# A change to a kernel

A Trainium2 kernel in raw Bass. Each change is traced through the code before it is run; then its result is given, and at the end why.

## The inputs

From the reference program:

~~~python
kernel_name = 'mk_xattn_ffn_d2_seqx_r4_a6fc45'
~~~

The reference program's inputs, by name, type and shape:

~~~text
x: float32 [16, 112, 256]
ctx_1024: float32 [16, 375, 256]
mask_BxSxS2_bk1: bool [16, 112, 375]
L0_xattn_Wq: float32 [16, 256, 16]
L0_xattn_bq: float32 [16, 16]
L0_xattn_Wk: float32 [16, 256, 16]
L0_xattn_bk: float32 [16, 16]
L0_xattn_Wv: float32 [16, 256, 16]
L0_xattn_bv: float32 [16, 16]
L0_xattn_Wo: float32 [256, 256]
L0_xattn_bo: float32 [256]
L0_ffn_w1: float32 [8, 256, 128]
L0_ffn_b1: float32 [8, 128]
L0_ffn_w2: float32 [8, 128, 256]
L0_ffn_b2: float32 [8, 256]
L0_ffn_centroids: float32 [8, 256]
L0_ffn_w_route: float32 [8, 256]
L1_xattn_Wq: float32 [256, 256]
L1_xattn_Wk: float32 [256, 256]
L1_xattn_Wv: float32 [256, 256]
L1_xattn_gru_wih: float32 [768, 256]
L1_xattn_gru_whh: float32 [768, 256]
L1_xattn_gru_bih: float32 [768]
L1_xattn_gru_bhh: float32 [768]
L1_xattn_slot_norm_w: float32 [256]
L1_xattn_input_norm_w: float32 [256]
L1_ffn_scale: float32 [256]
L1_ffn_centroids: float32 [8, 256]
L1_ffn_up_w: float32 [8, 256, 1024]
L1_ffn_down_w: float32 [8, 512, 256]
~~~

## The kernel

This version passes the check below. Parts that the changes do not touch are left out, as marked.

~~~python
import struct
from contextlib import ExitStack
import concourse.bass as bass
from concourse import mybir
F32 = mybir.dt.float32
F32R = mybir.dt.float32r
BF16 = mybir.dt.bfloat16
U8 = mybir.dt.uint8
U32 = mybir.dt.uint32
I32 = mybir.dt.int32
ALU = mybir.AluOpType
ACT = mybir.ActivationFunctionType
AX = mybir.AxisListType
def top_parts(value, count):
    parts = []
    for _ in range(count):
        part, = struct.unpack("<f", struct.pack("<I", struct.unpack("<I", struct.pack("<f", value))[0] & 0xFFFF0000))
# ... lines 18 to 20 left out
B, S, D, KEYS = 16, 112, 256, 375
P = 128
DC = D // P
H, DK = 16, 16
HC = P // DK
KT = 3
KP = KEYS // KT
HP = 32
E0, F0 = 8, 128
# ... lines 30 to 34 left out
NORM_EPS = 1e-12
# ... lines 36 to 45 left out
def norm_roots(pool, sig, wait, apart, mv, half, tmp, mean, roots, at):
    var = mv[:, :, 1]
    pool.sem_inc(apart.sem, 1)
    pool.tensor_scalar(tmp[:, 0, :], var, LN_EPS, None, ALU.add).then_inc(sig.sem, 1)
    pool.wait_ge(*wait(1))
    pool.sem_inc(apart.sem, 1)
    pool.tensor_tensor(roots[:, 0, at], tmp[:, 0, :], half, ALU.pow).then_inc(sig.sem, 1)
# ... lines 53 to 60 left out
    pool.tensor_scalar(tmp[:, 3, :], tmp[:, 2, :], RMS_EPS, None, ALU.add).then_inc(sig.sem, 1)
    pool.wait_ge(*wait(5))
    pool.sem_inc(apart.sem, 1)
    pool.tensor_tensor(roots[:, 1, at], tmp[:, 3, :], half, ALU.pow).then_inc(sig.sem, 1)
    pool.sem_inc(apart.sem, 1)
    pool.tensor_copy(mean[:, at], mv[:, :, 0]).then_inc(sig.sem, 1)
def phase_1(nc, ctx, a, t):
    def sb(name, shape, dt=F32):
        return ctx.enter_context(nc.sbuf_tensor(name, shape, dt))
    def psum(name, shape):
        return ctx.enter_context(nc.psum_tensor(name, shape, F32))
    def sem(name):
        return ctx.enter_context(nc.semaphore(name))
    x_all, ident, xnT_all, gates_all = t["x_all"], t["ident"], t["xnT_all"], t["gates"]
# ... lines 75 to 81 stand in the diff
    wo = sb("wo", [P, DC, D])
    bq = sb("bq", [P, DC])
    bk = sb("bk", [P, DC])
    bv = sb("bv", [P, DC])
    bo = sb("bo", [1, D])
    bvb = sb("bvb", [P, DC, P])
    bvo = sb("bvo", [P, D])
    b2 = sb("b2", [E0, D])
    cent = sb("cent", [E0, D])
    csq = sb("csq", [E0, D])
    cn = sb("cn", [E0, 3])
    cr = sb("cr", [P, DC, 2 * E0])
# ... lines 94 to 96 left out
    mhalf = sb("mhalf", [P, 1])
    rows32 = sb("rows32", [P, HP])
    shift = sb("shift", [P, 1])
    shiftq = sb("shiftq", [P, S], BF16)
# ... lines 101 to 107 stand in the diff
    maskf = [sb(f"maskf{i}", [S, KEYS]) for i in range(2)]
    ks = [[sb(f"k_{part}{i}", [P, DC, KW], F32R) for part in ("hi", "lo")] for i in range(2)]
    v = [sb(f"v{i}", [KP, KT, H * HP]) for i in range(2)]
    qT = sb("qT", [P, DC, S])
    qm = [sb(f"qm{p}", [P, DC, S]) for p in range(2)]
    qs = [[[sb(f"q_{part}{p}{i}", [P, DC, S], F32R) for part in ("hi", "lo")] for p in range(2)] for i in range(2)]
    mx = [sb(f"mx{i}", [S, H]) for i in range(2)]
    nmax = [sb(f"nmax{i}", [S, H]) for i in range(2)]
    esum = [sb(f"esum{i}", [S, H]) for i in range(2)]
    eT = sb("eT", [KP, ETQ, 4, KT * S])
    st, mv, rstd = sb("st", [S, 6]), sb("mv", [S, 2]), sb("rstd", [S, 2])
    xn, xnT = sb("xn", [S, D]), sb("xnT", [P, DC, S])
    rec, recx = sb("rec", [S, H]), sb("recx", [S, H, DK])
# ... lines 121 to 127 left out
    ex = rows[:S, 0:RING * KEYS].rearrange("p (r m) -> p r m", r=RING)
    sm = cols[:S, 0:RING * KEYS].rearrange("p (r m) -> p r m", r=RING)
    ps = psum("ps", [P, 4, 512])
    pt = psum("pt", [P, 2, 512])
    pf = psum("pf", [P, 2, 512])
    NW, NS = 5, 6
    w_in, s_in, x_in, rest_in, w2_in = (sem(n) for n in ("w_in", "s_in", "x_in", "rest_in", "w2_in"))
    loaded = [sem("loaded0"), sem("loaded1")]
    made, su_d, su_p, su_pe = sem("made"), sem("su_d"), sem("su_p"), sem("su_pe")
# ... lines 137 to 141 left out
    scored, masked, negd, exped, turned = sem("scored"), sem("masked"), sem("negd"), sem("exped"), sem("turned")
    c_act, c_dve = sem("c_act"), sem("c_dve")
    pf_pe = sem("pf_pe")
    oT_up, recd, recx_up = sem("oT_up"), sem("recd"), sem("recx_up")
    oTn_up, xa_up, stat2, root2, xn2_up = sem("oTn_up"), sem("xa_up"), sem("stat2"), sem("root2"), sem("xn2_up")
# ... lines 147 to 163 stand in the diff
        return {"f0": (xnT_up, b + 1), "f1": (q_ev, b + 1), "K0": (k_up, 2 * b + 1), "K1": (k_up, 2 * b + 2),
                "V0": (v_up, 2 * b + 1), "V1": (v_up, 2 * b + 2), "A0": (oT_up, 2 * b + 1), "A1": (oT_up, 2 * b + 2),
                "t0": (oTn_up, b + 1), "t1": (xa_up, b + 1), "t2": (xnT2_up, b + 1), "t3": (lg_up, b + 1),
                "t4": (gT_up, b + 1), "t5": (xb_up, b + 1), "u0": (su_d, 4), "u1": (su_d, 5)}[kind]
    def bank(kind, b):
        return pf[:, AT[kind, b] % 2, :]
# ... lines 170 to 176 stand in the diff
        return k % 4 // 2 * HC + 2 * j + k % 2
    def is_batch(b):
        return 0 <= b < B
    def is_quad(k):
        return 0 <= k < NQ
    block = ctx.enter_context(nc.Block())
    @block.sync
    def _(sp):
# ... lines 185 to 197 left out
        for dst, src in ((cent[:], a["cent"]),
                         (cr[:, :, E0:2 * E0], a["w_routeT"].rearrange("(c p) e -> p c e", p=P)),
                         (wo[:], a["wo"].rearrange("(c p) n -> p c n", p=P)),
                         (bv[:], a["bv"]),
                         (bo[:], a["bo"].rearrange("(o n) -> o n", o=1)),
                         (b2[:], a["b2"])):
            sp.dma_start(dst, src).then_inc(s_in, 16)
# ... lines 205 to 216 left out
    def _(pe):
# ... lines 218 to 222 left out
        def score(k):
# ... lines 224 to 228 left out
            if k:
                pe.wait_ge(masked, 4 * k)
# ... lines 231 to 233 left out
            for n, (x, y) in enumerate(passes):
                for j in range(4):
                    at = slice(j * HP, (j + 1) * HP)
                    m = pe.matmul(ps[:S, j, 0:KW], qs[par][p][x][at, c, :], ks[par][y][at, c, :],
# ... lines 238 to 240 left out
        def turn(k, j):
            i = 4 * k + j
            pe.wait_ge(exped, i + 1)
            if i >= 2:
                pe.wait_ge(*copied((i - 2) // 4, (i - 2) % 4))
            for kt in range(KT):
                m = pe.transpose(pt[:KP, j % 2, kt * S:(kt + 1) * S], ex[:, i % RING, kt * KP:(kt + 1) * KP], ident[:S, :S])
            m.then_inc(turned, 1)
        def turn_x(b):
            out = begin("f0", b)
            pe.wait_ge(xn_up, b + 1)
            for c in range(DC):
                m = pe.transpose(out[:, c * S:(c + 1) * S], xn[:, c * P:(c + 1) * P], ident[:S, :S])
            m.then_inc(pf_pe, 1)
        def queries(b):
            out = begin("f1", b)
            pe.wait_ge(xnT_up, b + 1)
            for o in range(DC):
                for c in range(DC):
                    m = pe.matmul(out[:, o * S:(o + 1) * S], wq[:, c, o * P:(o + 1) * P], xnT[:, c, :],
                                  start=(c == 0), stop=(c == DC - 1))
            m.then_inc(pf_pe, 1)
        def keys(b, o):
            out = begin(f"K{o}", b)
# ... lines 265 to 271 stand in the diff
            out = begin(f"V{n}", b)
# ... lines 273 to 279 stand in the diff
            out = begin(f"A{c}", b)
            k = 4 * b + 2 * c
            pe.wait_ge(v_up, 2 * b + 2)
            pe.wait_ge(*copied(k + 1, 2))
            pe.wait_ge(*copied(k + 1, 3))
            for p in range(2):
                for kt in range(KT):
                    for j in range(4):
                        h = head(k + p, j)
                        m = pe.matmul(out[j * HP:(j + 1) * HP, 0:S], v[b % 2][:, kt, h * HP:(h + 1) * HP],
                                      eT[:, (k + p) % ETQ, j, kt * S:(kt + 1) * S],
                                      start=(p == 0 and kt == 0), stop=(p == 1 and kt == KT - 1))
            m.then_inc(pf_pe, 1)
        def turn_sums(b):
            out = begin("t0", b)
            pe.wait_ge(recx_up, b + 1)
            for c in range(DC):
                m = pe.transpose(out[:, c * S:(c + 1) * S],
                                 recx[:, c * HC:(c + 1) * HC, :].rearrange("s h d -> s (h d)"), ident[:S, :S])
            m.then_inc(pf_pe, 1)
        def project(b):
            out = begin("t1", b)
# ... lines 302 to 305 left out
        def turn_x2(b):
            out = begin("t2", b)
            pe.wait_ge(xn2_up, b + 1)
            for c in range(DC):
                m = pe.transpose(out[:, c * S:(c + 1) * S], xn2[:, c * P:(c + 1) * P], ident[:S, :S])
            m.then_inc(pf_pe, 1)
        def logits(b):
            out = begin("t3", b)
            pe.wait_ge(xnT2_up, b + 1)
            pe.wait_ge(su_d, 5)
            for c in range(DC):
                m = pe.matmul(out[:S, 0:2 * E0], xnT_all[:, c, b * S:(b + 1) * S], cr[:, c, :],
                              start=(c == 0), stop=(c == DC - 1))
            m.then_inc(pf_pe, 1)
        def turn_gates(b):
            out = begin("t4", b)
            pe.wait_ge(gate_up, b + 1)
            pe.transpose(out[:E0, 0:S], gates_all[:, b, :], ident[:S, :S]).then_inc(pf_pe, 1)
        def gated_bias(b):
            out = begin("t5", b)
            pe.wait_ge(gT_up, b + 1)
            pe.matmul(out[:S, 0:D], gT[:, :], b2[:, :], start=True, stop=True).then_inc(pf_pe, 1)
        def bias_rows():
            out = begin("u0", 0)
            pe.wait_ge(s_in, 16 * NS)
            pe.wait_ge(su_d, 1)
            for c in range(DC):
                pe.matmul(out[:, 0:D], bvb[:, c, :], wo[:, c, :], start=(c == 0), stop=False)
            pe.matmul(out[:, 0:D], ones[0:1, :], bo[:, :], start=False, stop=True).then_inc(pf_pe, 1)
        def turn_centroids():
            out = begin("u1", 0)
            pe.wait_ge(su_d, 3)
            for c in range(DC):
                m = pe.transpose(out[:, c * E0:(c + 1) * E0], csq[:, c * P:(c + 1) * P], ident[:E0, :E0])
            m.then_inc(pf_pe, 1)
# ... lines 341 to 343 left out
        for k in PERIODS:
            b, r = k // 4, k % 4
            if is_quad(k):
                score(k)
            if is_quad(k - 1):
                turn(k - 1, 0)
# ... lines 350 to 403 stand in the diff
            if k >= ETQ:
                b_c = (k - ETQ) // 4, (k - ETQ) % 4 // 2
                act.wait_ge(*pf_done(f"A{b_c[1]}", b_c[0]))
            act.activation(eT[:, k % ETQ, j, :], pt[:KP, j % 2, 0:KT * S], ACT.Copy).then_inc(c_act, 1)
        def x_up(b):
            act.wait_ge(*pf_done("f0", b))
            act.activation(xnT[:, :, :].rearrange("p c s -> p (c s)"), bank("f0", b)[:, 0:DC * S], ACT.Copy).then_inc(xnT_up, 1)
        def keys_up(b, o):
            act.wait_ge(*pf_done(f"K{o}", b))
            if b >= 2:
                act.wait_ge(scored, 16 * (b - 1))
            act.activation(ks[b % 2][0][:, o, :], bank(f"K{o}", b)[:, 0:KW], ACT.Identity, bias=bk[:, o:o + 1]).then_inc(k_hi, 1)
        def values_up(b, n):
            act.wait_ge(*pf_done(f"V{n}", b))
            src, dst = bank(f"V{n}", b), v[b % 2]
            nt = 2 if n == 0 else 1
            to = dst[:, 2 * n:2 * n + nt, :].rearrange("k t (g q d) -> k (t g) q d", q=4, d=DK)[:, :, 0:4:3, :]
            act.activation(to, src[:KP, 0:nt * D].rearrange("k (g q d) -> k g q d", q=2, d=DK), ACT.Copy).then_inc(v_up, 1)
        def o_up(b, c):
            act.wait_ge(*pf_done(f"A{c}", b))
            if b:
                act.wait_ge(oTn_up, b)
            act.activation(oT[:, c, :], bank(f"A{c}", b)[:, 0:S], ACT.Copy).then_inc(oT_up, 1)
        def x2_up(b):
            act.wait_ge(*pf_done("t2", b))
            act.activation(xnT_all[:, :, b * S:(b + 1) * S], bank("t2", b)[:, 0:DC * S].rearrange("p (c s) -> p c s", c=DC),
                           ACT.Copy).then_inc(xnT2_up, 1)
        def gate_exp(b):
            act.wait_ge(gate_d, 4 * (b + 1))
            if b:
                act.wait_ge(gate_up, b)
            act.activation(eg[:], lgt[:], ACT.Exp, bias=ntop[:]).then_inc(gexp, 1)
        act.wait_ge(w_in, 16 * NW)
        for parts, whole in ((wks, wk), (wvs, wv)):
# ... lines 438 to 491 stand in the diff
            if b:
                dve.wait_ge(rooted, 2 * b)
            dve.bn_stats(st[:], x_all[:, b, :]).then_inc(stat, 1)
            dve.wait_ge(stat, 2 * b + 1)
            if b:
                dve.wait_ge(xn_up, b)
            dve.bn_aggr(mv[:], st[:]).then_inc(stat, 1)
        def queries_up(b):
            dve.wait_ge(*pf_done("f1", b))
            if b:
                dve.wait_ge(q_part, 2 * b)
            for c in range(DC):
                m = dve.tensor_scalar(qT[:, c, :], bank("f1", b)[:, c * S:(c + 1) * S], bq[:, c:c + 1], DK ** -0.5,
                                      ALU.add, ALU.mult)
            m.then_inc(q_ev, 1)
        def keys_lo(b, o):
            dve.wait_ge(k_hi, 2 * b + o + 1)
            dve.scalar_tensor_tensor(out=ks[b % 2][1][:, o, :], in0=bank(f"K{o}", b)[:, 0:KW], scalar=bk[:, o:o + 1],
                                     in1=ks[b % 2][0][:, o, :].bitcast(F32), op0=ALU.add, op1=ALU.subtract).then_inc(k_up, 1)
# ... lines 511 to 515 left out
        def normalise_o(b):
            dve.wait_ge(*pf_done("t0", b))
            dve.wait_ge(oT_up, 2 * b + 2)
            dve.tensor_tensor(oTn[:, :, :].rearrange("p c s -> p (c s)"), bank("t0", b)[:, 0:DC * S],
                              oT[:, :, :].rearrange("p c s -> p (c s)"), ALU.mult).then_inc(oTn_up, 1)
        def add_x(b):
            dve.wait_ge(*pf_done("t1", b))
            dve.wait_ge(biased, b + 1)
            dve.tensor_tensor(x_all[:, b, :], bank("t1", b)[:S, 0:D], x_all[:, b, :], ALU.add).then_inc(xa_up, 1)
            dve.wait_ge(xa_up, b + 1)
            dve.bn_stats(st2[:], x_all[:, b, :]).then_inc(stat2, 1)
            dve.wait_ge(stat2, 2 * b + 1)
            if b:
                dve.wait_ge(xn2_up, b)
            dve.bn_aggr(mv2[:], st2[:]).then_inc(stat2, 1)
        def choose(b):
            out = bank("t3", b)
            dve.wait_ge(*pf_done("t3", b))
            dve.tensor_copy(lg[:], out[:S, E0:2 * E0]).then_inc(gate_d, 1)
            dve.wait_ge(gate_d, 4 * b + 1)
            dve.wait_ge(root2, 6 * b + 6)
            dve.scalar_tensor_tensor(out=lgt[:], in0=out[:S, 0:E0], scalar=rs2[:, 5:6], in1=lg[:],
                                     op0=ALU.mult, op1=ALU.add).then_inc(lg_up, 1)
            dve.wait_ge(lg_up, b + 1)
            dve.max(top[:], lgt[:]).then_inc(gate_d, 1)
            dve.wait_ge(gate_d, 4 * b + 2)
            dve.tensor_scalar(ntop[:], top[:, 0:1], -1.0, None, ALU.mult).then_inc(gate_d, 1)
            dve.tensor_scalar(keep[:], lgt[:], top[:, 1:2], None, ALU.is_ge).then_inc(gate_d, 1)
        def gates(b):
            dve.wait_ge(gexp, b + 1)
            dve.tensor_tensor_reduce(ek[:], eg[:], keep[:], 1.0, 0.0, ALU.mult, ALU.add, gs[:]).then_inc(gate_c, 1)
            dve.wait_ge(gate_c, 2 * b + 1)
            dve.reciprocal(gr[:], gs[:]).then_inc(gate_c, 1)
            dve.wait_ge(gate_c, 2 * b + 2)
            dve.tensor_scalar(gates_all[:, b, :], ek[:], gr[:], None, ALU.mult).then_inc(gate_up, 1)
        def gates_up(b):
            dve.wait_ge(*pf_done("t4", b))
            dve.tensor_copy(gT[:], bank("t4", b)[:E0, 0:S]).then_inc(gT_up, 1)
        def add_bias(b):
            dve.wait_ge(*pf_done("t5", b))
            dve.tensor_tensor(x_all[:, b, :], bank("t5", b)[:S, 0:D], x_all[:, b, :], ALU.add).then_inc(xb_up, 1)
        dve.wait_ge(made, 5)
        dve.tensor_reduce(rows32[:], ident[:].rearrange("p (j r) -> p r j", j=4), AX.X, ALU.add).then_inc(made, 1)
        dve.wait_ge(made, 8)
        dve.tensor_reduce(hpar[:], hmask[:].rearrange("p (j q) -> p q j", q=2), AX.X, ALU.add).then_inc(made, 1)
        for n, part in enumerate(SHIFT):
            if n == 0:
                dve.tensor_scalar(shift[:], rows32[:, 0:1], part, None, ALU.mult).then_inc(shifted, 1)
            else:
                dve.wait_ge(shifted, n)
                dve.scalar_tensor_tensor(out=shift[:], in0=rows32[:, n:n + 1], scalar=part, in1=shift[:],
                                         op0=ALU.mult, op1=ALU.add).then_inc(shifted, 1)
        dve.wait_ge(shifted, 3)
        dve.tensor_copy(shiftq[:], shift[:, 0:1].to_broadcast([P, S])).then_inc(made, 1)
        dve.wait_ge(x_in, 16)
        stats(0)
        stats(1)
        for n, (parts, whole) in enumerate(((wks, wk), (wvs, wv))):
            dve.wait_ge(w_hi, n + 1)
# ... lines 575 to 628 stand in the diff
            pool.wait_ge(rooted, 2 * b + 1)
            pool.tensor_tensor(rstd[:, 1:2], rstd[:, 0:1], mhalf[:S, :], ALU.pow).then_inc(rooted, 1)
            pool.wait_ge(rooted, 2 * b + 2)
            if b:
                pool.wait_ge(*pf_done("f0", b - 1))
            pool.tensor_scalar(xn[:], x_all[:, b, :], mv[:, 0:1], rstd[:, 1:2], ALU.subtract, ALU.mult).then_inc(xn_up, 1)
# ... lines 635 to 643 stand in the diff
        def convert(b):
            if b >= 2:
                pool.wait_ge(masked, 16 * (b - 1))
            pool.tensor_copy(maskf[b % 2][:], mask8[b % 2][:]).then_inc(conv, 1)
        def bias(b):
            pool.wait_ge(xn_up, b + 1)
            pool.wait_ge(su_d, 4)
            pool.tensor_tensor(x_all[:, b, :], x_all[:, b, :], bvo[:S, :], ALU.add).then_inc(biased, 1)
        def queries(b):
# ... lines 653 to 665 left out
        def spread(b):
            pool.wait_ge(recd, b + 1)
            if b:
                pool.wait_ge(*pf_done("t0", b - 1))
            pool.tensor_copy(recx[:], rec[:, :].unsqueeze(2).to_broadcast([S, H, DK])).then_inc(recx_up, 1)
        def normalise2(b):
# ... lines 672 to 674 left out
            pool.tensor_scalar(rs2[:, 0:1], mv2[:, 1:2], LN_EPS, None, ALU.add).then_inc(root2, 1)
            pool.wait_ge(root2, 6 * b + 1)
            pool.tensor_tensor(rs2[:, 1:2], rs2[:, 0:1], mhalf[:S, :], ALU.pow).then_inc(root2, 1)
            pool.wait_ge(root2, 6 * b + 2)
            if b:
                pool.wait_ge(*pf_done("t2", b - 1))
# ... lines 681 to 685 left out
            pool.tensor_scalar(rs2[:, 4:5], rs2[:, 3:4], float(D), NORM_EPS ** 2, ALU.mult, ALU.max).then_inc(root2, 1)
            pool.wait_ge(root2, 6 * b + 5)
            pool.tensor_tensor(rs2[:, 5:6], rs2[:, 4:5], mhalf[:S, :], ALU.pow).then_inc(root2, 1)
# ... lines 689 to 691 left out
        pool.memset(mhalf[:], -0.5).then_inc(made, 1)
# ... lines 693 to 695 left out
        pool.wait_ge(made, 6)
        pool.affine_select(out=hmask[:], in_=hmask[:], compare_op=ALU.is_ge, fill=0.0, base=0,
                           pattern=[[-DK, HC]], channel_multiplier=1).then_inc(made, 1)
# ... lines 699 to 705 stand in the diff
        normalise(0)
        for par in range(2):
            m = pool.memset(v[par][:], 0.0)
# ... lines 709 to 723 stand in the diff
                    split(b + 1)
            elif r == 1:
# ... lines 726 to 740 stand in the diff
        return ctx.enter_context(nc.sbuf_tensor(name, shape, dt))
    def sem(name, per=1):
        return Sig(ctx.enter_context(nc.semaphore(name)), per)
    x_all, xnT_all, gates_all, w1, b1, w2 = (t[k] for k in ("x_all", "xnT_all", "gates", "w1", "b1", "w2"))
    LAG, RING = 2, 4
    passes = ((0, 0), (0, 1), (1, 0))
    w1s = [sb(f"w1_{part}", [P, DC, E0 * F0], F32R) for part in ("hi", "lo")]
    w2s = [sb(f"w2_{part}", [P, E0, D], F32R) for part in ("hi", "lo")]
    xs = [sb(f"xnT_{part}", [P, DC, B * S], F32R) for part in ("hi", "lo")]
    hid = sb("hid", [P, 2, GN])
    hs = [sb(f"hid_{part}", [P, RING, GN], F32R) for part in ("hi", "lo")]
    ph = ctx.enter_context(nc.psum_tensor("ph", [P, 2, 512], F32))
    py = ctx.enter_context(nc.psum_tensor("py", [P, 2, GB, D], F32))
# ... lines 754 to 760 left out
    st, mv, mhalf = sb("p2_st", [S, GB, 6]), sb("p2_mv", [S, GB, 2]), sb("mhalf2", [S, 1])
# ... lines 762 to 776 left out
    squared = sem("squared", GB * KT)
# ... lines 778 to 786 left out
    def _(sp):
        def load(b, par):
            sp.dma_start(rows[:, par], a["ctx"][b].rearrange("(t p) d -> p t d", p=KP)).then_inc(rows_in[par].sem, 16)
# ... lines 790 to 793 left out
        with sp.Fori(1, B // 2) as j:
            for par in range(2):
                sp.wait_ge(squared.sem, (2 * j + par - 1) * KT)
# ... lines 797 to 842 left out
    def _(act):
        def body(g, first):
            for e in range(E0):
# ... lines 846 to 848 left out
                act.activation(hid[:, e % 2, :], ph[:, e % 2, 0:GN], ACT.Gelu, bias=b1[:, e:e + 1]).then_inc(gelud.sem, 1)
# ... lines 850 to 858 left out
        def square(g, j, first):
            i, kt = j // KT, j % KT
# ... lines 861 to 866 left out
            act.activation(sqr[:], rows[:, i % 2, kt, :], ACT.Square, accum_out=rsq[:, j:j + 1]).then_inc(squared.sem, 1)
# ... lines 868 to 876 left out
    def _(dve):
        def body(g, first):
            for e in range(E0):
                dve.wait_ge(*expert(g, e + 1))
                for i in range(GB):
# ... lines 882 to 884 left out
                    dve.scalar_tensor_tensor(out=x, in0=py[:S, e % 2, i, :], scalar=gates_all[:, g * GB + i, e:e + 1],
                                             in1=x, op0=ALU.mult, op1=ALU.add).then_inc(added.sem, 1)
# ... lines 887 to 896 left out
        hi, lo = wg
# ... lines 898 to 912 left out
        dve.tensor_tensor(t["brz"][:], bih[:, 0:4], bhh[:, 0:4], ALU.add).then_inc(su.sem, 1)
# ... lines 914 to 920 left out
    def _(pool):
# ... lines 922 to 939 left out
        def row_roots(g):
            at = bass.ds(g * GB * KT, GB * KT)
            pool.wait_ge(*squared(g, GB * KT))
            pool.sem_inc(apart.sem, 1)
            pool.tensor_scalar(rms[:], rsq[:], 1.0 / D, RMS_EPS, ALU.mult, ALU.add).then_inc(rooted.sem, 1)
            pool.wait_ge(*rooted(g, 1))
            pool.sem_inc(apart.sem, 1)
            pool.tensor_tensor(t["row_root"][:, at], rms[:], half_k[:, 0:1].to_broadcast([KP, GB * KT]), ALU.pow).then_inc(rooted.sem, 1)
# ... lines 948 to 955 left out
        pool.memset(mhalf[:], -0.5).then_inc(halved.sem, 1)
# ... lines 957 to 977 left out
def context_loads(sp, a, b, cx, cT, i, c_in):
    for kt in range(KT):
        sp.dma_start(cx[:, i, kt, 0:D], a["ctx"][b, kt * KP:(kt + 1) * KP, :]).then_inc(c_in.sem, 16)
    sp.dma_start(cT[:, i], a["ctxT"][b].rearrange("(c p) m -> p c m", p=P)).then_inc(c_in.sem, 16)
def phase_3(nc, ctx, a, t):
    def sb(name, shape, dt=F32):
        return ctx.enter_context(nc.sbuf_tensor(name, shape, dt))
# ... lines 985 to 1002 left out
    mhalf = sb("mhalf3", [P, 1])
# ... lines 1004 to 1006 left out
    hs = [[sb(f"h_{part}{g}", [P, DC, GN], F32R) for part in ("hi", "lo")] for g in range(2)]
    us = [[sb(f"u_{part}{g}", [P, DC, GN], F32R) for part in ("hi", "lo")] for g in range(2)]
# ... lines 1009 to 1024 left out
    made = Sig(ctx.enter_context(nc.semaphore("x_made")))
    blanked = Sig(ctx.enter_context(nc.semaphore("x_blank")))
    apart = Sig(ctx.enter_context(nc.semaphore("x_apart")))
    c_in = [t["c_in0"], sem("c_in1", 16 * (KT + 1) * GB, "sp")]
# ... lines 1029 to 1099 left out
    def _(sp):
# ... lines 1101 to 1108 left out
        sp.dma_start(t["rows_by_place"].rearrange("(t p) d -> p t d", p=P),
                     blank[:, :].unsqueeze(1).to_broadcast([P, MT, PLACE_ROW])).then_inc(t["zeroed"].sem, 16)
# ... lines 1111 to 1231 left out
    def _(act):
        def do(what, i, n, K):
# ... lines 1234 to 1261 left out
            elif what == "g" and STEP[i] in AT_A:
                kind, c = STEP[i]
                ps = pg[:, i % 2, 0:GN]
                if kind == "xn":
                    act.wait_ge(*at(d_g, K, 8 * n + 5 + c))
                    act.wait_ge(*at(d_h, K, 2 * n))
                    act.activation(nn[:, c, :], hh[:, c, :], ACT.Tanh, bias=bih[:, 4 + c:5 + c]).then_inc(a_g.sem, 1)
                else:
# ... lines 1270 to 1272 left out
                    act.activation(dst[:, c, :], ps, ACT.Tanh, scale=0.5, bias=brz[:, col:col + 1]).then_inc(a_g.sem, 1)
# ... lines 1274 to 1285 left out
    def _(dve):
        def do(what, i, n, K):
# ... lines 1288 to 1295 left out
            elif what == "SS":
                dve.wait_ge(*at(pe_ss, K, n - 1))
                dve.wait_ge(*at(p_r, K, n - 2))
                dve.tensor_scalar(ms[:], pa[:S, 0, D + DC * S:D + DC * S + GB], 1.0 / D, RMS_EPS, ALU.mult, ALU.add).then_inc(d_ss.sem, 1)
# ... lines 1300 to 1303 left out
            elif what == "S":
# ... lines 1305 to 1308 left out
                dve.tensor_reduce(nm[:, i, :], pc[:KP, i % 2, 0:KT * S].rearrange("p (t s) -> p t s", t=KT),
                                  AX.X, ALU.max, negate=True).then_inc(d_m.sem, 1)
                dve.wait_ge(*at(d_m, K, 2 * k - 1))
                dve.tensor_tensor(nb[:, i, :], nm[:, i, :], kr[g][:, i * KT:(i + 1) * KT], ALU.mult).then_inc(d_m.sem, 1)
            elif what == "N":
# ... lines 1314 to 1316 left out
                dve.tensor_tensor(er[:, i, :], er[:, i, :], kr[g][:, i * KT:(i + 1) * KT], ALU.mult).then_inc(d_e.sem, 1)
# ... lines 1318 to 1320 left out
            elif what == "U":
                dve.wait_ge(*at(pe_u, K, k))
                dve.tensor_scalar(uk[:, i % 2, 0:1], pu[:S, i % 2, D:D + 1], SLOT_EPS, None, ALU.add).then_inc(d_u.sem, 1)
# ... lines 1324 to 1328 left out
            elif what == "X":
# ... lines 1330 to 1333 left out
                hi, lo = (part[:, :, i * S:(i + 1) * S] for part in us[g])
                dve.tensor_copy(hi, full).then_inc(d_xh.sem, 1)
                dve.wait_ge(*at(d_xh, K, k))
                dve.tensor_tensor(lo, full, hi.bitcast(F32), ALU.subtract).then_inc(d_x.sem, 1)
            elif what == "g":
                kind, c = STEP[i]
                ps = pg[:, i % 2, 0:GN]
                if kind == "hn":
                    dve.wait_ge(*at(pe_g, K, 8 * n + i + 1))
                    dve.tensor_scalar(hh[:, c, :], ps, bhh[:, 4 + c:5 + c], 0.5, ALU.add, ALU.mult).then_inc(d_g.sem, 1)
                elif kind == "xn":
# ... lines 1345 to 1347 left out
                    dve.tensor_tensor(hh[:, c, :], ps, hh[:, c, :], ALU.add).then_inc(d_g.sem, 1)
            elif what == "R":
                dve.wait_ge(*at(d_g, K, 8 * n + i + 1))
                dve.wait_ge(*at(a_g, K, 6 * n + 1 + i))
                dve.scalar_tensor_tensor(out=hh[:, i, :], in0=tr[:, i, :], scalar=1.0, in1=hh[:, i, :],
                                         op0=ALU.add, op1=ALU.mult).then_inc(d_g.sem, 1)
            elif what == "H":
                state(n, i, K, hT[g])
            elif what == "fin":
                for j in range(GB):
                    x = x_all[:, (2 * K + g) * GB + j, :]
                    dve.wait_ge(*at(pe_f, K, g * GB + j + 1))
                    dve.tensor_tensor(x, pu[:S, j % 2, 0:D], x, ALU.add).then_inc(d_f.sem, 1)
# ... lines 1361 to 1369 left out
        def state(n, c, K, new):
            dve.wait_ge(*at(p_d, K, 2 * n + c + 1))
            dve.wait_ge(*at(a_g, K, 6 * n + 4 + 2 * c))
            dve.scalar_tensor_tensor(out=tz[:, c, :], in0=tz[:, c, :], scalar=1.0, in1=df[:, c, :],
                                     op0=ALU.add, op1=ALU.mult).then_inc(d_g.sem, 1)
            dve.wait_ge(*at(d_g, K, 8 * n + 7 + c))
            dve.wait_ge(*at(p_lo, K, DC * (n + 1)))
            dve.scalar_tensor_tensor(out=new[:, c, :], in0=tz[:, c, :], scalar=0.5, in1=nn[:, c, :],
                                     op0=ALU.mult, op1=ALU.add).then_inc(d_h.sem, 1)
        iterations(dve, "dve", do)
    @block.gpsimd
    def _(pool):
        def do(what, i, n, K):
# ... lines 1383 to 1400 left out
            elif what == "SS":
                pool.wait_ge(*at(d_ss, K, n - 1))
                pool.wait_ge(*at(a_q, K, n * GB))
                pool.tensor_tensor(rinv[:], ms[:], mhalf[:S, 0:1].to_broadcast([S, GB]), ALU.pow).then_inc(p_r.sem, 1)
# ... lines 1405 to 1409 left out
        def low(n, c, K):
            pool.wait_ge(*at(a_hi, K, DC * n + c + 1))
            hi, lo = hs[n % 2]
            pool.tensor_tensor(lo[:, c, :], hT[n % 2][:, c, :], hi[:, c, :].bitcast(F32), ALU.subtract).then_inc(p_lo.sem, 1)
# ... lines 1414 to 1419 left out
def phase_4(nc, ctx, a, t, out):
    def sb(name, shape, dt=F32):
        return ctx.enter_context(nc.sbuf_tensor("e_" + name, shape, dt))
# ... lines 1423 to 1431 left out
    RING = 4
# ... lines 1433 to 1436 left out
    ny, csq = sb("ny", [S, E1]), sb("csq4", [P, DC, E1])
    onesf, onesb = sb("onesf", [P, S]), sb("onesb", [S, S], BF16)
    before = sb("before", [S, S], BF16)
# ... lines 1440 to 1466 left out
    pt, pd = psum("pt4", [P, 512]), psum("pd4", [P, 512])
    ph = psum("ph4", [P, 2, 2, 512])
    pz, py = psum("pz4", [P, 512]), psum("py4", [P, 512])
    xbank = [pt, py]
    s_in, u_in = sem("s_in"), sem("u_in")
# ... lines 1472 to 1497 left out
    def _(sp):
        sp.dma_start(scale[:], a["scale"].to_broadcast([S, D])).then_inc(s_in.sem, 16)
        sp.dma_start(cT1[:], a["centT"].rearrange("(c p) e -> p c e", p=P)).then_inc(s_in.sem, 16)
# ... lines 1501 to 1521 left out
    def _(pe):
# ... lines 1523 to 1527 left out
        def turn_x(b, par):
            pe.wait_ge(nrm.sem, b + 3)
            pe.wait_ge(tup.sem, b + 1)
            for c in range(DC):
                m = pe.transpose(xbank[par][:, c * S:(c + 1) * S], xn[:, par, c * P:(c + 1) * P], ident[:S, :S])
            m.then_inc(tpd.sem, 1)
# ... lines 1534 to 1552 left out
        def turn(j, i, q, first):
            pe.wait_ge(x_in[q].sem, 16 * (i + 1))
            if not first:
                pe.wait_ge(t_up.sem, j)
            else:
                pe.wait_ge(dotd.sem, B)
            for c in range(DC):
                m = pe.transpose(pt[:, c * P:(c + 1) * P], xt[:, q, c * P:(c + 1) * P], ident[:, :])
            m.then_inc(t_pe.sem, 1)
# ... lines 1562 to 1636 left out
    def _(dve):
        dve.wait_ge(s_in.sem, 32)
        dve.tensor_tensor(csq[:], cT1[:], cT1[:], ALU.mult).then_inc(v.sem, 1)
# ... lines 1640 to 1697 left out
        dve.tensor_tensor(rank[:], pd[:S, 0:BE].rearrange("s (b e) -> s b e", b=B), rank[:], ALU.add).then_inc(chosen.sem, 1)
# ... lines 1699 to 1701 left out
        dve.tensor_tensor(rank[:], rank[:], first[:, :].unsqueeze(1).to_broadcast([S, B, E1]), ALU.add).then_inc(chosen.sem, 1)
# ... lines 1703 to 1712 left out
        def turned(j, par, first):
# ... lines 1714 to 1781 left out
        def sb(c, name, shape, dt=F32):
            return c.enter_context(nc.sbuf_tensor(name, shape, dt))
# ... lines 1784 to 1799 left out
            t.update({"gates": sb(slots, "gates", [S, B, E0]), "b1": sb(slots, "b1", [P, E0])})
# ... lines 1801 to 1804 left out
            t.update({name: [sb(slots, f"{name}_{part}", [P, DC, 3 * D], F32R) for part in ("hi", "lo")] for name in ("wg", "wh")})
# ... lines 1806 to 1854 left out
~~~

## The check

Each version is built for the chip and then run in the instruction-level simulator with its race detector on. The run must end, and the outputs must be finite and agree with the reference within bounds. A version can fail by a data race, a semaphore race, a deadlock, NaN or inf, wrong values, a read of memory that it has not written, or a refusal by the build. The simulator fills memory that was never written with NaN and refuses most reads of bytes that still belong to an earlier tile.

## Change 1, to the kernel above

~~~diff
--- before.py
+++ after.py
@@ -75,7 +75,7 @@
     NQ = 4 * B
     KW = KEYS + KEYS % 2
     RING = 8
-    ETQ = 3
+    ETQ = 4
     wq = sb("wq", [P, DC, D])
     wk = sb("wk", [P, DC, D])
     wv = sb("wv", [P, DC, D])
@@ -101,7 +101,7 @@
     onesk = sb("onesk", [P, KW], BF16)
     passes = ((0, 0), (0, 1), (1, 0))
     ctxT = [sb(f"ctxT{i}", [P, DC, KEYS]) for i in range(2)]
-    ctxs = [sb(f"ctx_{part}", [P, DC, KW], F32R) for part in ("hi", "lo")]
+    ctxs = [[sb(f"ctx_{part}{i}", [P, DC, KW], F32R) for part in ("hi", "lo")] for i in range(2)]
     wks = [sb(f"wk_{part}", [P, DC, D], F32R) for part in ("hi", "lo")]
     wvs = [sb(f"wv_{part}", [P, DC, D], F32R) for part in ("hi", "lo")]
     mask8 = [sb(f"mask8_{i}", [S, KEYS], U8) for i in range(2)]
@@ -147,17 +147,17 @@
     xnT2_up, lg_up, gate_d, gexp, gate_up = sem("xnT2_up"), sem("lg_up"), sem("gate_d"), sem("gexp"), sem("gate_up")
     gT_up, xb_up = sem("gT_up"), sem("xb_up")
     q_half, gate_c, shifted = sem("q_half"), sem("gate_c"), sem("shifted")
-    ORDER = ((("f0", 1), ("t3", -2), ("A1", -1)),
-             (("f1", 1), ("t0", -1), ("K0", 1), ("t1", -1)),
-             (("t4", -2), ("A0", 0), ("t5", -2)),
-             (("K1", 1), ("V0", 1), ("V1", 1), ("t2", -1)))
-    PERIODS = range(-4, NQ + 8)
+    ORDER = ((("f1", 1), ("t2", -2), ("K1", 0), ("t5", -3)),
+             (("A1", -1), ("V0", 0), ("t3", -2)),
+             (("t0", -1), ("V1", 0), ("f0", 2), ("t1", -1)),
+             (("K0", 1), ("A0", 0), ("t4", -2)))
+    PERIODS = range(-6, NQ + 16)
     USES = []
     for k0 in PERIODS:
         for kind0, off0 in ORDER[k0 % 4]:
             if 0 <= k0 // 4 + off0 < B:
                 USES.append((kind0, k0 // 4 + off0))
-            if (kind0, k0) == ("f0", 0):
+            if (kind0, k0) == ("V0", 1):
                 USES += [("u0", 0), ("u1", 0)]
     AT = {u: i for i, u in enumerate(USES)}
     def evacuated(kind, b):
@@ -170,7 +170,7 @@
     def pf_done(kind, b):
         return pf_pe, AT[kind, b] + 1
     def copied(k, j):
-        return (c_act, 3 * k + j + 1) if j < 3 else (c_dve, k + 1)
+        return (c_act, 2 * k + j + 1) if j < 2 else (c_dve, 2 * k + j - 1)
     def quad(k):
         return k // 4, k % 4 // 2, k % 2
     def head(k, j):
@@ -265,7 +265,7 @@
             pe.wait_ge(c_split, 2 * b + 2)
             terms = [(c, *xy) for c in range(DC) for xy in passes]
             for i, (c, x, y) in enumerate(terms):
-                m = pe.matmul(out[:, 0:KW], wks[x][:, c, o * P:(o + 1) * P], ctxs[y][:, c, :],
+                m = pe.matmul(out[:, 0:KW], wks[x][:, c, o * P:(o + 1) * P], ctxs[b % 2][y][:, c, :],
                               start=(i == 0), stop=(i == len(terms) - 1))
             m.then_inc(pf_pe, 1)
         def values(b, n):
@@ -273,7 +273,7 @@
             for kt in ((0, 1) if n == 0 else (2,)):
                 terms = [(c, *xy) for c in range(DC) for xy in passes]
                 for i, (c, x, y) in enumerate(terms):
-                    m = pe.matmul(out[:KP, kt % 2 * D:(kt % 2 + 1) * D], ctxs[x][:, c, kt * KP:(kt + 1) * KP],
+                    m = pe.matmul(out[:KP, kt % 2 * D:(kt % 2 + 1) * D], ctxs[b % 2][x][:, c, kt * KP:(kt + 1) * KP],
                                   wvs[y][:, c, :], start=(i == 0), stop=(i == len(terms) - 1))
             m.then_inc(pf_pe, 1)
         def attend(b, c):
@@ -350,54 +350,56 @@
                 turn(k - 1, 1)
             if r == 0:
                 if is_batch(b + 1):
-                    turn_x(b + 1)
+                    queries(b + 1)
+                if is_batch(b - 2):
+                    turn_x2(b - 2)
+            elif r == 1:
+                if is_batch(b - 1):
+                    attend(b - 1, 1)
+            elif r == 2:
+                if is_batch(b - 1):
+                    turn_sums(b - 1)
+                if is_batch(b):
+                    values(b, 1)
+            else:
+                if is_batch(b + 1):
+                    keys(b + 1, 0)
+            if is_quad(k - 1):
+                turn(k - 1, 2)
+                turn(k - 1, 3)
+            if r == 0:
+                if is_batch(b):
+                    keys(b, 1)
+                if is_batch(b - 3):
+                    gated_bias(b - 3)
+            elif r == 1:
+                if is_batch(b):
+                    values(b, 0)
                 if b == 0:
                     bias_rows()
                     turn_centroids()
                 if is_batch(b - 2):
                     logits(b - 2)
-            elif r == 1:
-                if is_batch(b + 1):
-                    queries(b + 1)
-            elif r == 3:
-                if is_batch(b + 1):
-                    keys(b + 1, 1)
-                    values(b + 1, 0)
-            if is_quad(k - 1):
-                turn(k - 1, 2)
-                turn(k - 1, 3)
-            if r == 0:
-                if is_batch(b - 1):
-                    attend(b - 1, 1)
-            elif r == 1:
-                if is_batch(b - 1):
-                    turn_sums(b - 1)
-                if is_batch(b + 1):
-                    keys(b + 1, 0)
+            elif r == 2:
+                if is_batch(b + 2):
+                    turn_x(b + 2)
                 if is_batch(b - 1):
                     project(b - 1)
-            elif r == 2:
-                if is_batch(b - 2):
-                    turn_gates(b - 2)
+            else:
                 if is_batch(b):
                     attend(b, 0)
                 if is_batch(b - 2):
-                    gated_bias(b - 2)
-            else:
-                if is_batch(b + 1):
-                    values(b + 1, 1)
-                if is_batch(b - 1):
-                    turn_x2(b - 1)
+                    turn_gates(b - 2)
     @block.scalar
     def _(act):
         def exp(k, j):
             i, h, par = 4 * k + j, head(k, j), k // 4 % 2
-            act.wait_ge(negd, i + 1)
+            act.wait_ge(negd, i // 2 + 1)
             if i >= RING:
                 act.wait_ge(turned, i - RING + 1)
             if j == 0 and k % 4 == 0 and k // 4 >= 2:
                 act.wait_ge(recd, k // 4 - 1)
-            act.activation(ex[:, i % RING, :], sm[:, i % RING, :], ACT.Exp, bias=nmax[par][:, h:h + 1],
+            act.activation(ex[:, i % RING, :], sm[:, i % RING, :], ACT.Exp, bias=nmax[par][:, i % H:i % H + 1],
                            accum_out=esum[par][:, h:h + 1]).then_inc(exped, 1)
         def copy(k, j):
             act.wait_ge(turned, 4 * k + j + 1)
@@ -438,54 +440,53 @@
             act.activation(parts[0][:], whole[:], ACT.Copy).then_inc(w_hi, 1)
         for k in PERIODS:
             b, r = k // 4, k % 4
+            if r == 0 and is_batch(b - 1):
+                o_up(b - 1, 0)
+            if r == 1 and is_batch(b - 2):
+                x2_up(b - 2)
+            if r == 1 and is_batch(b):
+                keys_up(b, 1)
+            if r == 2 and is_batch(b):
+                values_up(b, 0)
+            if r == 3 and is_batch(b + 2):
+                x_up(b + 2)
             if is_quad(k - 1):
                 copy(k - 1, 0)
                 copy(k - 1, 1)
-            if r == 0 and is_batch(b + 1):
-                x_up(b + 1)
-            if r == 1 and is_batch(b - 2):
-                gate_exp(b - 2)
-            if r == 2 and k >= 0 and is_batch(b + 1):
-                keys_up(b + 1, 0)
-            if r == 1 and k < 0:
-                keys_up(0, 0)
-            if r == 3 and is_batch(b + 1):
-                keys_up(b + 1, 1)
             if is_quad(k):
                 exp(k, 0)
                 exp(k, 1)
-            if is_quad(k - 1):
-                copy(k - 1, 2)
+            if r == 1 and is_batch(b - 1):
+                o_up(b - 1, 1)
+            if r == 2 and is_batch(b):
+                values_up(b, 1)
             if r == 3 and is_batch(b + 1):
-                values_up(b + 1, 0)
+                keys_up(b + 1, 0)
             if is_quad(k):
                 exp(k, 2)
                 exp(k, 3)
-            if r == 0 and is_batch(b - 1):
-                o_up(b - 1, 1)
-            if r == 2 and is_batch(b):
-                o_up(b, 0)
-            if r == 3:
-                if is_batch(b + 1):
-                    values_up(b + 1, 1)
-                if is_batch(b - 1):
-                    x2_up(b - 1)
+            if r == 2 and is_batch(b - 2):
+                gate_exp(b - 2)
     @block.vector
     def _(dve):
         def mask_max(k, j):
-            i, h, par = 4 * k + j, head(k, j), k // 4 % 2
+            i, par = 4 * k + j, k // 4 % 2
             dve.wait_ge(scored, i + 1)
             if i % 16 == 0:
                 dve.wait_ge(conv, k // 4 + 1)
             if i >= RING:
                 dve.wait_ge(exped, i - RING + 1)
             dve.tensor_tensor_reduce(sm[:, i % RING, :], ps[:S, j, 0:KEYS], maskf[par][:], 1.0, -3.4028234e38, ALU.mult, ALU.max,
-                                     mx[par][:, h:h + 1]).then_inc(masked, 1)
-        def copy(k):
-            dve.wait_ge(turned, 4 * k + 4)
+                                     mx[par][:, i % H:i % H + 1]).then_inc(masked, 1)
+        def negate(k, j):
+            i, par = 4 * k + j, k // 4 % 2
+            dve.wait_ge(masked, i + 2)
+            dve.tensor_scalar(nmax[par][:, i % H:i % H + 2], mx[par][:, i % H:i % H + 2], -1.0, None, ALU.mult).then_inc(negd, 1)
+        def copy(k, j):
+            dve.wait_ge(turned, 4 * k + j + 1)
             if k >= ETQ:
                 dve.wait_ge(*pf_done(f"A{(k - ETQ) % 4 // 2}", (k - ETQ) // 4))
-            dve.tensor_copy(eT[:, k % ETQ, 3, :], pt[:KP, 1, 0:KT * S]).then_inc(c_dve, 1)
+            dve.tensor_copy(eT[:, k % ETQ, j, :], pt[:KP, j % 2, 0:KT * S]).then_inc(c_dve, 1)
         def stats(b):
             if b == 2:
                 dve.wait_ge(rest_in, 16)
@@ -575,54 +576,51 @@
             dve.tensor_tensor(parts[1][:], whole[:], parts[0][:].bitcast(F32), ALU.subtract).then_inc(w_lo, 1)
         for k in PERIODS:
             b, r = k // 4, k % 4
+            if r == 0 and is_batch(b - 3):
+                gates_up(b - 3)
+            if r == 1 and is_batch(b - 3):
+                add_bias(b - 3)
+            if r == 2 and is_batch(b - 2):
+                choose(b - 2)
+            if r == 3 and is_batch(b - 1):
+                add_x(b - 1)
             if is_quad(k):
                 mask_max(k, 0)
                 mask_max(k, 1)
+                mask_max(k, 2)
+                negate(k, 0)
+                mask_max(k, 3)
             if r == 0 and is_batch(b - 1):
                 recip(b - 1)
-            if r == 1 and is_batch(b + 1):
+            if r == 3 and is_batch(b - 2):
+                gates(b - 2)
+            if is_quad(k):
+                negate(k, 2)
+            if r == 0 and is_batch(b + 1):
                 queries_up(b + 1)
-            if r == 1 and k < 0:
-                keys_lo(0, 0)
-            if r == 2 and k >= 0 and is_batch(b + 1):
+            if r == 1 and is_batch(b):
+                keys_lo(b, 1)
+            if is_quad(k - 1):
+                copy(k - 1, 2)
+                copy(k - 1, 3)
+            if r == 2 and is_batch(b - 1):
+                normalise_o(b - 1)
+            if r == 3 and is_batch(b + 1):
                 keys_lo(b + 1, 0)
-            if r == 3 and is_batch(b + 1):
-                keys_lo(b + 1, 1)
-            if is_quad(k):
-                mask_max(k, 2)
-                mask_max(k, 3)
-            if is_quad(k - 1):
-                copy(k - 1)
-            if r == 0:
-                if k == 0:
-                    dve.wait_ge(s_in, 16 * NS)
-                    dve.tensor_copy(bvb[:], bv[:, :].unsqueeze(2).to_broadcast([P, DC, P])).then_inc(su_d, 1)
-                    dve.tensor_tensor_reduce(csq[:], cent[:], cent[:], 1.0, 0.0, ALU.mult, ALU.add, cn[:, 0:1]).then_inc(su_d, 1)
-                    dve.wait_ge(su_p, 2)
-                    dve.tensor_scalar(csq[:], cent[:], cn[:, 2:3], None, ALU.mult).then_inc(su_d, 1)
-                    dve.wait_ge(*pf_done("u0", 0))
-                    dve.tensor_copy(bvo[:], bank("u0", 0)[:, 0:D]).then_inc(su_d, 1)
-                    dve.wait_ge(*pf_done("u1", 0))
-                    dve.tensor_copy(cr[:, :, 0:E0], bank("u1", 0)[:, 0:DC * E0].rearrange("p (c e) -> p c e", c=DC)).then_inc(su_d, 1)
-                if is_batch(b - 2):
-                    choose(b - 2)
-            elif r == 1:
-                if is_batch(b - 1):
-                    normalise_o(b - 1)
-                    add_x(b - 1)
-            elif r == 2:
-                if is_batch(b - 2):
-                    gates(b - 2)
-                    gates_up(b - 2)
-                    add_bias(b - 2)
-            elif is_batch(b + 3) and k >= 0 or k == -1:
-                stats(b + 3)
+            if r == 0 and k >= 0 and is_batch(b + 2):
+                stats(b + 2)
+            if k == 1:
+                dve.wait_ge(s_in, 16 * NS)
+                dve.tensor_copy(bvb[:], bv[:, :].unsqueeze(2).to_broadcast([P, DC, P])).then_inc(su_d, 1)
+                dve.tensor_tensor_reduce(csq[:], cent[:], cent[:], 1.0, 0.0, ALU.mult, ALU.add, cn[:, 0:1]).then_inc(su_d, 1)
+                dve.wait_ge(su_p, 2)
+                dve.tensor_scalar(csq[:], cent[:], cn[:, 2:3], None, ALU.mult).then_inc(su_d, 1)
+                dve.wait_ge(*pf_done("u0", 0))
+                dve.tensor_copy(bvo[:], bank("u0", 0)[:, 0:D]).then_inc(su_d, 1)
+                dve.wait_ge(*pf_done("u1", 0))
+                dve.tensor_copy(cr[:, :, 0:E0], bank("u1", 0)[:, 0:DC * E0].rearrange("p (c e) -> p c e", c=DC)).then_inc(su_d, 1)
     @block.gpsimd
     def _(pool):
-        def negate(k, j):
-            i, h, par = 4 * k + j, head(k, j), k // 4 % 2
-            pool.wait_ge(masked, i + 1)
-            pool.tensor_scalar(nmax[par][:, h:h + 1], mx[par][:, h:h + 1], -1.0, None, ALU.mult).then_inc(negd, 1)
         def normalise(b):
             pool.wait_ge(stat, 2 * b + 2)
             pool.tensor_scalar(rstd[:, 0:1], mv[:, 1:2], LN_EPS, None, ALU.add).then_inc(rooted, 1)
@@ -635,9 +633,9 @@
         def split(b):
             par = b % 2
             pool.wait_ge(loaded[par], 32 * (b // 2 + 1))
-            if b:
-                pool.wait_ge(*pf_done("V1", b - 1))
-            hi, lo = (part[:, :, 0:KEYS] for part in ctxs)
+            if b >= 2:
+                pool.wait_ge(*pf_done("V1", b - 2))
+            hi, lo = (part[:, :, 0:KEYS] for part in ctxs[par])
             pool.tensor_copy(hi, ctxT[par][:]).then_inc(c_split, 1)
             pool.wait_ge(c_split, 2 * b + 1)
             pool.tensor_tensor(lo, ctxT[par][:], hi.bitcast(F32), ALU.subtract).then_inc(c_split, 1)
@@ -699,7 +697,7 @@
         pool.wait_ge(made, 7)
         pool.affine_select(out=hmask[:], in_=hmask[:], compare_op=ALU.is_ge, fill=0.0, base=DK - 1,
                            pattern=[[DK, HC]], channel_multiplier=-1).then_inc(made, 1)
-        for part in ctxs:
+        for part in (*ctxs[0], *ctxs[1]):
             pool.memset(part[:, :, KEYS:KW].bitcast(F32), 0.0)
         pool.memset(onesk[:], 1.0)
         pool.wait_ge(made, 10)
@@ -709,15 +707,7 @@
         m.then_inc(made, 1)
         for k in PERIODS:
             b, r = k // 4, k % 4
-            if is_quad(k):
-                for j in range(4):
-                    negate(k, j)
             if r == 0:
-                if k == 0:
-                    pool.wait_ge(su_d, 2)
-                    pool.tensor_scalar(cn[:, 1:2], cn[:, 0:1], NORM_EPS ** 2, None, ALU.max).then_inc(su_p, 1)
-                    pool.wait_ge(su_p, 1)
-                    pool.tensor_tensor(cn[:, 2:3], cn[:, 1:2], mhalf[:E0, :], ALU.pow).then_inc(su_p, 1)
                 if is_batch(b - 1):
                     spread(b - 1)
                 if is_batch(b + 1):
@@ -726,15 +716,20 @@
                 if is_batch(b + 1):
                     queries(b + 1)
                 if k == 1:
+                    pool.wait_ge(su_d, 2)
+                    pool.tensor_scalar(cn[:, 1:2], cn[:, 0:1], NORM_EPS ** 2, None, ALU.max).then_inc(su_p, 1)
+                    pool.wait_ge(su_p, 1)
+                    pool.tensor_tensor(cn[:, 2:3], cn[:, 1:2], mhalf[:E0, :], ALU.pow).then_inc(su_p, 1)
                     bias(0)
                 if k >= 0 and is_batch(b + 1):
                     bias(b + 1)
             elif r == 2:
+                if is_batch(b + 1):
+                    convert(b + 1)
+            else:
                 if is_batch(b - 1):
                     normalise2(b - 1)
-                if is_batch(b + 1):
-                    convert(b + 1)
-            elif is_batch(b + 2):
+            if r == 1 and is_batch(b + 2):
                 normalise(b + 2)
 def phase_2(nc, ctx, a, t):
     def sb(name, shape, dt=F32):
~~~

### Trace

1. Hunks in order.
 - `ETQ` 3→4 (`eT` slots).
 - `ctxs` becomes two pairs.
 - `ORDER`, `PERIODS` and the `u0`/`u1` position change the `pf` bank schedule.
 - `copied` gives ACT j=0,1 and DVE j=2,3.
 - `keys` and `values` read `ctxs[b % 2]`.
 - The PE period body is reordered.
 - `exp` waits `negd, i // 2 + 1` and reads `nmax` column `i % H`.
 - The ACT body is reordered.
 - `mask_max` writes `mx` column `i % H`; `negate` moves from Pool to DVE, two columns at a time; DVE `copy` takes j.
 - The DVE body is reordered; setup moves to k=1 and `stats(b + 2)` to r=0.
 - `split` waits `V1` of b-2; four pads are memset.
 - Pool's setup, `normalise2` and `normalise` move.

2. Space. `eT` grows by 4·336·4 = 5376 bytes and `ctxs` by 2·2·376·4 = 6016, so 11392 bytes per partition. The total cannot be formed, because many allocations are left out. PSUM stays at 4+2+2 banks.

3. Does PE's program order match `USES`?
 - r0: `queries(b+1)`, `turn_x2(b-2)`, `keys(b,1)`, `gated_bias(b-3)` against f1, t2, K1, t5.
 - r1: A1, V0, then u0/u1 at k=1, then t3; PE has attend, values, bias_rows, turn_centroids, logits.
 - r2: t0, V1, f0, t1, the same.
 - r3: K0, A0, t4, the same.

 The range -6..79 covers f0(0) at k=-6 and t5(15) at k=72. They match.

4. First trips. `USES`: 0 f0(0), 1 f1(0), 2 f0(1), 3 K0(0), 4 f1(1), 5 K1(0), 6 V0(0), 7 u0, 8 u1, 9 V1(0), 10 f0(2), 11 K0(1), 12 A0(0), 13 f1(2), 14 K1(1), 15 A1(0). The body of `begin` is left out; `evacuated` suggests a wait on the use two earlier.
 - f0(0) needs `normalise(0)` from setup.
 - `x_up(0)` is at k=-5 and f1(0) at k=-4.
 - `normalise(1)` at k=-3 precedes f0(1) at k=-2.
 - K0(0) at k=-1 has `split(0)` from k=-4.
 - `keys_up(0,0)` and `keys_lo(0,0)` are at k=-1, before `score(0)`.
 - `convert(0)` is at k=-2.

 Every producer exists.

5. Does the setup at k=1 deadlock? u0 needs `keys_lo(0,1)`, which DVE issues earlier in k=1, and `su_d` 1. u1 needs `values_up(0,0)`, at ACT's k=2 top. ACT gets there after `exp(1,3)`, whose `negate(1,2)` precedes DVE's setup block. `su_d` 3 needs `su_p` 2; Pool issues it after `queries(1)`, whose `q_ev` 2 came at DVE k=0. `bias(0)` then waits `su_d` 4, fed by u0. V1(0) waits u0's evacuation and f0(2) waits u1's. No cycle.

6. Steady trip, with b the batch of the period.
 - f1(b+1) waits A0(b-1): `o_up(b-1,0)`, ACT r0 top.
 - t2(b-2) waits t4(b-3): `gates_up`, DVE r0 top.
 - K1 waits f1: `queries_up`, DVE r0, after masks that need `score(k)`.
 - t5(b-3) waits t2(b-2): ACT r1 top. ACT must first finish r0, where `exp(4b,3)` needs `turned` of quad k-2 only.
 - A1(b-1) waits K1(b): `keys_lo(b,1)` stands before `copy(k - 1, 2)`, so PE's still unissued turns are not needed.
 - V0 waits t5: DVE r1 top.
 - t3 waits A1: ACT r1 middle.
 - t0 waits V0: ACT r2 top.
 - V1 waits t3: `choose`, DVE r2 top.
 - f0(b+2) waits t0: DVE r2, after copies whose turns PE has issued.
 - t1 waits V1: ACT r2 middle.
 - K0(b+1) waits f0: ACT r3 top.
 - A0 waits t1: `add_x`, DVE r3 top.
 - t4 waits K0: DVE r3 end.

 This closes without a cycle. In the transitions t2(0) at k=8 waits A0(1), and t4(0) at k=11 waits K0(3), both satisfiable.

7. `attend` now waits twice on DVE: `copied(k + 1, 2)` and `copied(k + 1, 3)`. Are the ACT copies of j=0,1 ordered? `turn(k+1,2)` waits `copied(k+1,0)` and `turn(k+1,3)` waits `copied(k+1,1)`, and PE runs both before `attend`: A0(b) at 4b+3 needs quads 4b and 4b+1, and A1(b) at 4b+5 needs quad 4b+3, turned in period 4b+4. PE's own waits carry the order.

8. `pt` banks. Bank 0 is copied by ACT (j=0), then DVE (j=2). `turn(k,2)` waits `c_act` 2k+1; `turn(k+1,0)` waits `c_dve` 2k+1 and `turn(k+1,1)` waits 2k+2. Counts agree with two increments per quad on each engine, so no two engines meet in a bank.

9. `eT` reuse: quad 4 waits A0(0), issued at k=3, and is copied at k=5. Quad 6 waits A1(0), issued at k=5, and is copied at k=7. Both are reachable.

10. Maxima. `negate(k,0)` waits masked 4k+2 and `negate(k,2)` waits 4k+4, in that issue order. `exp` with i=0,1 waits `negd` 1, and i=2,3 waits 2. The columns are i%16 at writer, negator and reader; `esum` keeps head columns for `recip`. Could `nmax` be overwritten early? The same column returns 32 rows later, and `mask_max` has waited `exped, i - RING + 1`. Safe.

11. `ctxs`. `split(b+1)` at 4b waits V1(b-1), issued at 4b-2, which follows K0, K1 and V0 of b-1. The pads of both pairs are memset before Pool's first split; each Q7 core works its share in order, and PE waits `c_split`. Indices agree at all readers.

12. Single buffers under the new order.
 - `xn`: `normalise(b+2)` waits f0(b+1).
 - `xnT`: `x_up(b+2)` waits f0(b+2), which PE issued after f1(b+1).
 - `mv`: `stats(b+2)` waits `xn_up` b+2, given at 4b-3.
 - `rs2`: `choose(b-2)` reads it at r2; `add_x(b-1)` follows on DVE after `lg_up` is waited, and `normalise2(b-1)` consumes that `mv2`, though its opening wait is left out.
 - `lgt`, `ntop`: `gates` waits `gexp` before the next `choose`; `keep`: `gates` waits `gate_c` after reading it.
 - `gT`: t4 of the next batch follows t5.
 - `oTn`: t0(b) follows t1(b-1).

13. `score(4b)` now runs before K1(b). Chunk 0 covers quads 4b and 4b+1, and `keys_lo(b,1)` at 4b+1 writes chunk 1, needed at 4b+2. The wait on `k_up` inside `score` is left out. If it asks 2b+2 for every quad, PE would hang at k=0; if it is per chunk, it holds. The counts in `evacuated` are per chunk, but the line is unseen.

14. Weighing. No printed line gives a race, a miscount or a cycle. The riskiest new access is `attend` reading ACT-made `eT` parts, closed by `pe.wait_ge(*copied((i - 2) // 4, (i - 2) % 4))`. The remaining doubts are the unseen `score` wait and the space total. The forecast is a pass.

Verdict before the run: it passes the check (chance of passing: 80 in 100).

### Result

The version passed the check.

## Why change 1 passed

A near version deadlocked:

~~~text
DeadlockException: Deadlock detected!
simulate(): machine quiescent with 16 timeline(s) still parked — deadlock:
  Core 0: PL waits for DVE, DVE waits for PE, PE waits for PL.
  The program has branches, so an instruction said to be still to come may never run.
  Core 0: PL is stuck at I-8403 (TensorScalarPtr, kernel.py:626): stat (Sem117) is 6 and must be >= 8. DVE I-6264 (BNStats, kernel.py:495) would add 1, but comes 2 instruct
~~~

From that version to this one (the hunks that bear on the fault; 7 others are left out):

~~~diff
--- before.py
+++ after.py
@@ -148,9 +148,9 @@
     gT_up, xb_up = sem("gT_up"), sem("xb_up")
     q_half, gate_c, shifted = sem("q_half"), sem("gate_c"), sem("shifted")
-    ORDER = ((("f1", 1), ("t2", -1), ("K1", 0), ("t5", -2)),
-             (("A1", -1), ("V0", 0), ("t3", -1)),
+    ORDER = ((("f1", 1), ("t2", -2), ("K1", 0), ("t5", -3)),
+             (("A1", -1), ("V0", 0), ("t3", -2)),
              (("t0", -1), ("V1", 0), ("f0", 2), ("t1", -1)),
-             (("K0", 1), ("A0", 0), ("t4", -1)))
-    PERIODS = range(-6, NQ + 8)
+             (("K0", 1), ("A0", 0), ("t4", -2)))
+    PERIODS = range(-6, NQ + 16)
     USES = []
     for k0 in PERIODS:
@@ -352,6 +352,6 @@
                 if is_batch(b + 1):
                     queries(b + 1)
-                if is_batch(b - 1):
-                    turn_x2(b - 1)
+                if is_batch(b - 2):
+                    turn_x2(b - 2)
             elif r == 1:
                 if is_batch(b - 1):
~~~

The easiest break is the place of `turn_x2` in PE's queue. For batch n, `turn_x2(n)` waits `xn2_up, b + 1`. That needs `normalise2(n)` (Pool, period 4n+7), then `add_x(n)` (DVE, 4n+7), then t1 from `project(n)` (PE, 4n+6). PE runs its stream in order, so the turn must come after 4n+6. `turn_x2(b - 2)` puts it at 4n+8, and `("t2", -2)` gives the bank schedule the same place.

The near version had `turn_x2(b - 1)`, period 4n+4: `turn_x2(0)` at k=4 waited for a result that needs `project(0)` at k=6, behind it on the same queue.

The message shows the loop closing even sooner. Pool is at `normalise(3)` (k=5), which needs `stat` 8 and sees 6. The missing BNStats belongs to `stats(3)`, DVE k=4, behind `copy(3, 2)` and `copy(3, 3)`. Those need `turn(3, 2)` and `turn(3, 3)`, which PE issues after `turn_x2(0)`. PE waits for Pool's `normalise2(0)` at k=7, behind `normalise(3)`. The Pool wait is printed; the exact DVE and PE instructions are likely, since the message is cut. The rule, that a wait must not depend on work later in its own queue, comes from the code and the message.

On a chip. No chip run of this version is shown, and a pass in the simulator leaves that open.

The trace in hindsight. The forecast was right. Step 6 decided it, but it followed only bank reuse (t2 waits t4, t5 waits t2). No step followed `xn2_up` from `turn_x2` back through `normalise2` and `add_x` to `project`, the chain that broke the near version, so the main risk was left unclosed. Steps 4 and 6 rested on the left-out body of `begin`, and step 12 on the left-out opening wait of `normalise2`. Step 13 left open the `k_up` wait in `score`; the pass rules out a wait for 2b+2 on every quad, since PE would have hung at k=0. The space doubt of step 2 is settled as well: the build accepted the extra 11392 bytes per partition.

To carry over. When the stages of a software pipeline move to other periods, follow each data wait, besides the bank waits, back through every engine to its first producer, and check that no producer stands later in the waiting engine's own queue.
